# A change to a kernel

A Trainium2 kernel in raw Bass. Each change is traced through the code before it is run; then its result is given, and at the end why.

## The inputs

From the reference program:

~~~python
kernel_name = 'mk_conv_seq_d4_conv_nchw512_r2_6983b7'
~~~

The reference program's inputs, by name, type and shape:

~~~text
x: float32 [8, 256, 32, 32]
L0_conv_w_proj: float32 [256, 768]
L0_conv_b_proj: float32 [768]
L0_conv_w_out: float32 [256, 256]
L0_conv_b_out: float32 [256]
L1_conv_gn_w: float32 [256]
L1_conv_gn_b: float32 [256]
L1_conv_wq: float32 [256, 256]
L1_conv_bq: float32 [256]
L1_conv_wk: float32 [256, 256]
L1_conv_bk: float32 [256]
L1_conv_wv: float32 [256, 256]
L1_conv_bv: float32 [256]
L1_conv_wo: float32 [256, 256]
L1_conv_bo: float32 [256]
L2_conv_f_w: float32 [256, 256]
L2_conv_f_b: float32 [256]
L2_conv_g_w: float32 [256, 256]
L2_conv_g_b: float32 [256]
L2_conv_h_w: float32 [256, 256]
L2_conv_h_b: float32 [256]
L2_conv_o_w: float32 [256, 256]
L2_conv_o_b: float32 [256]
L3_conv_w_qk: float32 [256, 256]
L3_conv_b_qk: float32 [256]
L3_conv_w_v: float32 [256, 256]
L3_conv_b_v: float32 [256]
L3_conv_mix_weight: float32 [2, 32]
L3_conv_w_out: float32 [256, 256]
L3_conv_bn_weight: float32 [256]
L3_conv_bn_bias: float32 [256]
~~~

## The kernel

This version passes the check below. Parts that the changes do not touch are left out, as marked.

~~~python
from contextlib import ExitStack
import concourse.bass as bass
from concourse import mybir
F32 = mybir.dt.float32
F32R = mybir.dt.float32r
ALU = mybir.AluOpType
ACT = mybir.ActivationFunctionType
X = mybir.AxisListType.X
P = 128
B = 8
C = 256
N = 1024
CT = C // P
NT = N // P
HALF = N // 2
HEADS = 8
D = C // HEADS
G = P // D
NG = HEADS // G
# ... lines 20 to 45 stand in the diff
        s += [("s", layer, it) for it in range(NT)]
        s += [("v", layer, 0), ("v", layer, 1), ("m", layer)]
        for n in range(NT):
            s += [("st", layer, n)]
            s += [("pv", layer, n - 1)] if n else []
            s += [("den", layer, 0)] if n == NT // 2 else []
        s += [("pv", layer, NT - 1), ("den", layer, 1)]
# ... lines 53 to 65 stand in the diff
        s += [("qk_hi", layer, t, ct) for t in range(2) for ct in range(CT)]
        s += [("v_hi", layer, 0), ("v_hi", layer, 1)]
        for n in range(NT):
            s += [("exp_hi", layer, n), ("exp", layer, n)]
            s += [("pv_out", layer, 0)] if n == NT // 2 else []
        s += [("pv_out", layer, 1)]
    s += [("x3_hi", 0), ("x3_hi", 1), ("kt_exp", 0), ("kt_exp", 1), ("mix_exp",), ("g_hi", 0), ("g_hi", 1),
# ... lines 73 to 91 stand in the diff
        s += [("gn", k) for k in range(4)] if layer == 1 else []
        s += [("var", layer), ("newton", layer, 0), ("newton", layer, 1), ("newton", layer, 2)]
        s += [("scale", layer), ("offset", layer), ("shift", layer)] if layer == 1 else [("shift", layer)]
        for ct in range(CT):
# ... lines 96 to 109 left out
    s += [("mix", k) for k in range(4)] + [("mix_sum",), ("mix_rec",), ("mix_pi",)]
    s += [("g_lo", 0), ("g_lo", 1), ("smt_lo", 0), ("smt_lo", 1)]
# ... lines 112 to 118 stand in the diff
    def __init__(self, names):
        assert len(set(names)) == len(names)
        self.names, self.count, self.place = names, len(names), {n: k + 1 for k, n in enumerate(names)}
    def at(self, b, *name):
        return (b + 1) * self.count + self.place[name]
# ... lines 124 to 127 left out
    def one(self, *name):
        assert self.todo.pop(0) == name, name
        return 1
def last_reader(name):
    kind, rest = name[0], name[1:]
# ... lines 133 to 139 stand in the diff
        "kt": ("vector", "kt_in", *rest), "qv": ("vector", "qv_in"), "mt": ("vector", "kbar"),
        "g": ("vector", "g_lo", CT - 1), "smt": ("vector", "smt_lo", *rest), "z": ("scalar", "z_kept", *rest),
    }[kind]
def conv_seq_kernel(nc, x, L0_w_proj, L0_b_proj, L0_w_out, L0_b_out, L1_gn_w, L1_gn_b, L1_wq, L1_bq,
                    L1_wk, L1_bk, L1_wv, L1_bv, L1_wo, L1_bo, L2_f_w, L2_f_b, L2_g_w, L2_g_b, L2_h_w,
# ... lines 145 to 151 stand in the diff
    def leaver(b, *name):
        k = place[name]
        former = tiles[k - SLOTS] if k >= SLOTS else [n for n in tiles if slot(*n) == k][-1]
# ... lines 155 to 163 left out
    with ExitStack() as ctx:
        def sb(name, shape, dt=F32):
            return ctx.enter_context(nc.sbuf_tensor(name, shape, dt))
        def sem(name):
            return ctx.enter_context(nc.semaphore(name))
        def share(*uses):
            made = {}
            for use in uses[:-1]:
                with ExitStack() as short:
                    for name, shape, dt in use:
                        made[name] = short.enter_context(nc.sbuf_tensor(name, shape, dt))
            for name, shape, dt in uses[-1]:
                made[name] = sb(name, shape, dt)
            return made
        w0h = sb("w0h", [P, CT, 3, C], F32R)
        w0l = sb("w0l", [P, CT, 3, C], F32R)
        wo0h = sb("wo0h", [P, CT, C], F32R)
        wo0l = sb("wo0l", [P, CT, C], F32R)
# ... lines 182 to 184 left out
        ident = sb("ident", [P, P])
        ones = sb("ones", [P, P])
        ones_r = sb("ones_r", [P, P], F32R)
        gn_avg = sb("gn_avg", [P, P])
        heads_mask = sb("heads_mask", [P, P])
        mix_own = sb("mix_own", [P, P])
# ... lines 191 to 196 stand in the diff
        small = sb("small", [P, 128])
# ... lines 198 to 209 stand in the diff
        stage, p0, qk_r = shared["stage"], shared["p0"], shared["qk_r"]
        shared = share([("vh", [P, NT, C], F32R), ("vl", [P, NT, C], F32R), ("ph", [P, 2, N], F32R),
                        ("pl", [P, 2, N], F32R), ("p12", [P, 2, N], F32), ("tmp", [P, N], F32),
# ... lines 213 to 222 left out
        zin, xin3, fin, stack = (shared[n] for n in ("zin", "xin3", "fin", "stack"))
        tile = [ctx.enter_context(nc.psum_tensor(f"tile{k}", [P, N], F32)) for k in range(SLOTS)]
        pv = ctx.enter_context(nc.psum_tensor("pv", [P, N], F32))
        names = ["bq0", "bk0", "bv0", "bo0", "gnw", "gnb", "bq1", "bk1", "bv1", "bo1", "bq2", "bk2",
                 "bv2", "bo2", "b3", "bnw", "bnb", "bvo1", "bvo2", "scale", "shift", "bnscale", "bnshift"]
        def col(name, ct=None):
            k = 2 * names.index(name)
            return cols[:, k:k + 2] if ct is None else cols[:, k + ct:k + ct + 1]
# ... lines 231 to 242 left out
        weights_in = sem("weights_in"); vectors_in = sem("vectors_in"); consts_made = sem("consts_made")
        setup_tensor = sem("setup_tensor"); setup_scalar = sem("setup_scalar"); setup_vector = sem("setup_vector")
        tensor_done = sem("tensor_done"); scalar_done = sem("scalar_done")
# ... lines 246 to 256 stand in the diff
        block = ctx.enter_context(nc.Block())
        @block.sync
        def _(sp):
# ... lines 260 to 265 left out
            sp.dma_start(x_in[:], x_v[0]).then_inc(x_loaded, 16)
# ... lines 267 to 270 left out
            for name, v in (("bo0", L0_b_out), ("gnw", L1_gn_w), ("gnb", L1_gn_b), ("bq1", L1_bq),
                            ("bk1", L1_bk), ("bv1", L1_bv), ("bo1", L1_bo), ("bq2", L2_f_b), ("bk2", L2_g_b),
                            ("bv2", L2_h_b), ("bo2", L2_o_b), ("b3", L3_b_qk), ("bnw", L3_bn_w), ("bnb", L3_bn_b)):
                sp.dma_start(col(name), v.rearrange("(t p) -> p t", p=P)).then_inc(vectors_in, 16)
            for h in range(G):
                sp.dma_start(mixcol[D * h:D * h + D, :], L3_mix.rearrange("m d -> d m")).then_inc(vectors_in, 16)
            for k, v in enumerate((L3_b_qk, L3_b_v)):
                sp.dma_start(b3row[:, k * C:(k + 1) * C],
                             v.rearrange("(a n) -> a n", a=1).broadcast_to((P, C))).then_inc(vectors_in, 16)
            sp.wait_ge(setup_scalar, 19)
            sp.dma_start(w3f_dram, w3f[:]).then_inc(w3_kept, 16)
            sp.dma_start(wo3_dram, wo3[:]).then_inc(w3_kept, 16)
            sp.wait_ge(w3_kept, 32)
# ... lines 284 to 298 stand in the diff
                sp.dma_start(wo3[:], wo3_dram).then_inc(w3_back, 16)
                if not last:
                    sp.dma_start(x_in[:], x_v[b + 1]).then_inc(x_loaded, 16)
                sp.wait_ge(vector_done, vector.at(b, "x", 2, 1, 1))
                sp.dma_start(x3_dram[b], act[:]).then_inc(x3_stored, 16)
                sp.wait_ge(scalar_done, scalar.at(b, "z_kept", CT - 1))
                sp.dma_start(z_dram[b], zbuf[:]).then_inc(z_stored, 16)
# ... lines 306 to 308 left out
            sp.wait_ge(x3_stored, 16 * B)
# ... lines 310 to 325 left out
        def _(pool):
            pe = nc.gpsimd
            made = 0
            def note(ins):
                nonlocal made
                made += 1
                ins.then_inc(consts_made, 1)
                pool.wait_ge(consts_made, made)
# ... lines 334 to 344 left out
            for m, w in ((gn_avg, 8), (heads_mask, D)):
                v = m[:].rearrange("p (a w) -> p a w", w=w)
                note(pe.affine_select(out=v, in_=v, compare_op=ALU.is_ge, fill=0.0, base=0,
# ... lines 348 to 364 stand in the diff
                a5 = act[:].rearrange("p t (y c s) -> p t y c s", y=2 * POOLED, s=2)
                r5 = row_sum[:].rearrange("p t (y s) c -> p t y s c", s=2)
                x4 = xp[:].rearrange("p t (y c) -> p t y c", y=POOLED)
                pool.wait_ge(vector_done, vector.at(b, "x", 2, 1, 1))
                for k in range(5):
                    if k:
                        pool.wait_ge(pool_done, gps.at(b, "pool", k - 1, CT - 1))
# ... lines 372 to 382 left out
        def _(act_e):
            sc = nc.scalar
            ID = ACT.Identity
            def tile_wait(b, *name):
                act_e.wait_ge(tensor_done, tensor.at(b, *name))
                return tile[slot(*name)][:]
            act_e.wait_ge(weights_in, 16 * 13)
            w0 = stage[:, 0:3 * U].rearrange("p (t h s d) -> p t s h d", t=CT, h=HEADS, s=3)
            for ct in range(CT):
                for s in range(3):
# ... lines 393 to 399 stand in the diff
            for k, dst in enumerate((flat(wqk[1, "q", "h"]), flat(wqk[1, "k", "h"]), acc0[:, 0, 0:U],
                                     flat(wqk[2, "q", "h"]), flat(wqk[2, "k", "h"]), acc0[:, 1, 0:U],
                                     flat(w3h), None, flat(wo3))):
                act_e.wait_ge(setup_tensor, k + 1)
                src = tile[k % SLOTS][:, 0:U]
                src3 = src.rearrange("p (t n) -> p t n", t=CT)
                if k == 7:
                    sc.activation(w3f[:, :, C:], src3, ID).then_inc(setup_scalar, 1)
                else:
                    sc.activation(dst, src, ID).then_inc(setup_scalar, 1)
                if k == 6:
                    sc.activation(w3f[:, :, 0:C], src3, ID).then_inc(setup_scalar, 1)
            for k in range(2):
                act_e.wait_ge(setup_tensor, 10 + k)
                sc.activation(flat(wqk[1 + k, "v", "h"]), tile[k][:, 0:U], ID).then_inc(setup_scalar, 1)
            sc.activation(pairs[:, 46:47], ones[:, 0:1], ID).then_inc(scalar_done, scalar.count)
            with act_e.Fori(0, B) as b:
                scalar.start()
                act_e.wait_ge(x_loaded, 16 * b + 16)
                act_e.wait_ge(z_stored, 16 * b)
                act_e.wait_ge(x3_stored, 16 * b)
                act_e.wait_ge(pool_done, gps.before(b, "pool", 4, CT - 1))
                act_e.wait_ge(tensor_done, tensor.before(b, "z", CT - 1))
                for ct in range(CT):
                    sc.activation(xh[:, ct, :], x_in[:, ct, :], ID).then_inc(scalar_done, scalar.one("x_hi", ct))
# ... lines 425 to 472 stand in the diff
                        act_e.wait_ge(vector_done, vector.at(b, "x", 1, 1, 1))
                        for ct in range(CT):
                            sc.activation(side[:, 0, ct, :], act[:, ct, :], ID
                                          ).then_inc(scalar_done, scalar.one("feat_hi", ct))
                    act_e.wait_ge(vector_done, vector.at(b, "var", layer))
                    sc.activation(vln, veps, ACT.Ln).then_inc(scalar_done, scalar.one("ln", layer))
                    act_e.wait_ge(scalar_done, scalar.at(b, "ln", layer))
                    sc.activation(y0, vln, ACT.Exp, scale=-0.5).then_inc(scalar_done, scalar.one("inv_std", layer))
                    act_e.wait_ge(vector_done, vector.at(b, "shift", layer))
# ... lines 482 to 484 left out
                    for t in range(2):
                        for ct in range(CT):
                            sc.activation(qk_r[:, t, 0, ct, :], tile_wait(b, "qk", layer, t, ct), ID,
                                          bias=col(f"b{'qk'[t]}{layer}", ct)
# ... lines 489 to 493 left out
                        act_e.wait_ge(tensor_done, tensor.at(b, "pv", layer, 4 * half + 3))
# ... lines 495 to 500 left out
                            act_e.wait_ge(tensor_done, tensor.at(b, "pv", layer, n - 2))
# ... lines 502 to 543 left out
        def _(dve):
            ve = nc.vector
            TT, STT, TS = ve.tensor_tensor, ve.scalar_tensor_tensor, ve.tensor_scalar
# ... lines 547 to 555 left out
            for k, hi, lo in ((0, wqk[1, "q", "h"], wqk[1, "q", "l"]), (1, wqk[1, "k", "h"], wqk[1, "k", "l"]),
# ... lines 557 to 559 left out
                TT(flat(lo), tile[k % SLOTS][:, 0:U], f(flat(hi)), ALU.subtract).then_inc(setup_vector, 1)
            for k in range(2):
                dve.wait_ge(setup_scalar, 20 + k)
                TT(flat(wqk[1 + k, "v", "l"]), tile[k][:, 0:U], f(flat(wqk[1 + k, "v", "h"])), ALU.subtract
                   ).then_inc(setup_vector, 1)
            dve.wait_ge(setup_tensor, 12)
            dve.wait_ge(vectors_in, 16 * NVEC)
            for k in range(2):
                TT(col(f"bvo{k + 1}"), pv[:, 2 * k:2 * k + 2], col(f"bo{k + 1}"), ALU.add).then_inc(setup_vector, 1)
            for m in range(2):
# ... lines 570 to 575 stand in the diff
                vector.start()
                def own(*step):
                    dve.wait_ge(vector_done, vector.at(b, *step))
                def tile_wait(*name):
                    dve.wait_ge(tensor_done, tensor.at(b, *name))
                    return tile[slot(*name)]
                def scalar_wait(*step):
                    dve.wait_ge(scalar_done, scalar.at(b, *step))
                dve.wait_ge(tensor_done, tensor.before(b, "z", CT - 1))
                for ct in range(CT):
                    scalar_wait("x_hi", ct)
                    TT(xl[:, ct, :], x_in[:, ct, :], f(xh[:, ct, :]), ALU.subtract
                       ).then_inc(vector_done, vector.one("x_lo", ct))
                def qk0_lo(t, g):
                    scalar_wait("qk0_hi", t, g)
                    STT(qk_r[:, t, 1, g, :], tile[slot("qk0", t, g)][:], col(("bq0", "bk0")[t], g),
                        f(qk_r[:, t, 0, g, :]), ALU.add, ALU.subtract).then_inc(vector_done, vector.one("qk0_lo", t, g))
                def max0(g, h, it):
                    t = tile_wait("s0", g, h, it)
                    ve.tensor_reduce(maxima[:, h * NT + it:h * NT + it + 1], t[:], X, ALU.max
                                     ).then_inc(vector_done, vector.one("max0", g, h, it))
                def negate(key, heads, last):
# ... lines 598 to 600 left out
                    TS(hi, m3, -1.0, None, ALU.mult).then_inc(vector_done, vector.one("neg_hi", *key))
                    own("neg_hi", *key)
                    ve.tensor_copy(negmax[:, 0:heads, 0, :], f(hi)).then_inc(vector_done, vector.one("neg_copy", *key))
                    STT(negmax[:, 0:heads, 1, :], m3, -1.0, f(hi), ALU.mult, ALU.subtract
                        ).then_inc(vector_done, vector.one("neg_lo", *key))
                def spread(dst, src):
                    return TT(dst.rearrange("p (t n) -> p t n", t=NT),
                              src.rearrange("p (a n) -> p a n", a=1).broadcast_to((NMAX, NT, P)),
                              mask8[:].rearrange("p (t a) -> p t a", a=1).broadcast_to((NMAX, NT, P)), ALU.mult)
                def add0(g, jt, h):
                    scalar_wait("exp0", g, jt, h)
# ... lines 612 to 661 stand in the diff
                            ve.bn_stats(stats[:, ct, k, :], act[:, ct, k * HALF:(k + 1) * HALF]
                                        ).then_inc(vector_done, vector.one("stat", layer, 2 * ct + k))
                    own("stat", layer, 3)
                    ve.memset(pairs[:, 45:46], 0.0)
# ... lines 666 to 672 stand in the diff
                            TT(side[:, 1, ct, :], act[:, ct, :], f(side[:, 0, ct, :]), ALU.subtract
                               ).then_inc(vector_done, vector.one("feat_lo", ct))
                    statistics(layer)
                    own("mv", layer, 1)
                    if layer == 1:
                        t = tile_wait("gn", 0)
                        ve.tensor_copy(gmean, t[:, 0:2]).then_inc(vector_done, vector.one("gn", 0))
                        own("gn", 0)
                        TT(gdev, mv[:, :, 0], gmean, ALU.subtract).then_inc(vector_done, vector.one("gn", 1))
                        own("gn", 1)
                        TT(gsq, gdev, gdev, ALU.mult).then_inc(vector_done, vector.one("gn", 2))
# ... lines 684 to 738 left out
                    def reciprocal(half):
                        den = tile_wait("den", layer, half)
                        ve.reciprocal(den[:, 0:HALF], den[:, 0:HALF]).then_inc(vector_done, vector.one("rec", layer, half))
# ... lines 742 to 745 left out
                        TT(r3, r3, tile[slot("den", layer, half)][:, 0:HALF].rearrange("p (a n) -> p a n", a=1).broadcast_to((P, CT, HALF)),
                           ALU.mult).then_inc(vector_done, vector.one("out", layer, half))
# ... lines 748 to 764 left out
                                dve.wait_ge(tensor_done, tensor.at(b, "den", layer, 0))
# ... lines 766 to 856 left out
            for b in range(B):
                for ct in range(CT):
# ... lines 859 to 861 left out
                    TT(fin[:, b % 2, ct, :], zin[:, b % 2, ct, :], xin3[:, b % 2, ct, :], ALU.add).then_inc(bn_added, 1)
        @block.tensor
        def _(pe):
            mm = nc.tensor.matmul
            halves = [slice(0, HALF), slice(HALF, N)]
            def three(out, lhs, rhs, first=True, last=True):
                n, parts = len(lhs[0]), ((0, 0), (0, 1), (1, 0))
                for kt_ in range(n):
                    for m, (a, c) in enumerate(parts):
                        ins = mm(out, lhs[a][kt_], rhs[c][kt_], start=first and kt_ == 0 and m == 0,
# ... lines 872 to 878 stand in the diff
                    pe.wait_ge(setup_vector, (8, 9, 9, 10, 11, 11)[k - SLOTS])
                w = stage[:, (4 + k) * U:(5 + k) * U].rearrange("p (t n) -> p t n", t=CT)
# ... lines 881 to 886 left out
            pe.wait_ge(setup_vector, 12)
# ... lines 888 to 906 left out
            with pe.Fori(0, B) as b:
                tensor.start()
                def scalar_wait(*step):
                    pe.wait_ge(scalar_done, scalar.at(b, *step))
                def vector_wait(*step):
                    pe.wait_ge(vector_done, vector.at(b, *step))
                def free(*name):
                    engine, count = leaver(b, *name)
                    pe.wait_ge(scalar_done if engine == "scalar" else vector_done, count)
                    return tile[slot(*name)]
                kts = range(CT)
                def qk0(t, g):
                    o = free("qk0", t, g)
                    for s in halves:
                        ins = three(o[:, s], [[w[:, kt_, t, g * P:(g + 1) * P] for kt_ in kts] for w in (w0h, w0l)],
# ... lines 922 to 929 stand in the diff
                                 start=True, stop=True)
                    ins.then_inc(tensor_done, tensor.one("s0", g, h, it))
                def m0(g):
                    vector_wait("neg_lo", g)
                    o = free("m0", g)
                    for h in range(G):
                        ins = nc.tensor.transpose(o[0:NMAX, h * P:(h + 1) * P],
                                                  negmax[:, h].rearrange("p s t -> p (s t)"), ident[:])
                    ins.then_inc(tensor_done, tensor.one("m0", g))
# ... lines 939 to 944 stand in the diff
                                 start=True, stop=True)
                    ins.then_inc(tensor_done, tensor.one("st0", g, jt, h))
                def pv0(g, jt):
                    scalar_wait("exp0", g, jt, G - 1)
                    if jt == 0 and g == 1:
                        scalar_wait("pv0_out", 0)
                    for s in halves:
                        for h in range(G):
                            ins = mm(pv[D * h:D * h + D, s], v0[:, jt, g * P + D * h:g * P + D * h + D],
# ... lines 954 to 971 stand in the diff
                        ins = three(o[:, q * C:(q + 1) * C], [[v[:, kt_, i] for kt_ in kts] for v in (xh, xl)],
                                    [[w[:, kt_, 2, :] for kt_ in kts] for w in (w0h, w0l)])
# ... lines 974 to 1010 stand in the diff
                        mm(free("gn", 0)[:, 0:2], gn_avg[:], mv[:, :, 0], start=True, stop=True
                           ).then_inc(tensor_done, tensor.one("gn", 0))
                        vector_wait("gn", 3)
# ... lines 1014 to 1016 left out
                    vector_wait("norm_lo", layer, 1)
# ... lines 1018 to 1073 left out
                        ins.then_inc(tensor_done, tensor.one("pv", layer, n))
# ... lines 1075 to 1079 left out
                        ins.then_inc(tensor_done, tensor.one("den", layer, half))
# ... lines 1081 to 1158 left out
~~~

## The check

Each version is built for the chip and then run in the instruction-level simulator with its race detector on. The run must end, and the outputs must be finite and agree with the reference within bounds. A version can fail by a data race, a semaphore race, a deadlock, NaN or inf, wrong values, a read of memory that it has not written, or a refusal by the build. The simulator fills memory that was never written with NaN and refuses most reads of bytes that still belong to an earlier tile.

## Change 1, to the kernel above

~~~diff
--- before.py
+++ after.py
@@ -20,26 +20,32 @@
 IMAX = 96
 NMAX = 2 * NT
 K0 = IMAX + NMAX
+SEG = D // NT
 SLOTS = 3
 WIN = 16
 POOLED = 16
 N2 = POOLED * POOLED
+def adder(g, jt, h):
+    if jt in (0, NT - 1):
+        return None
+    on_pool = 2 + (jt % 2 == 0) if g == 0 else 1 + (jt % 2 == 0)
+    return "pool" if h < on_pool else "vector"
 def tensor_steps():
-    s = [("qk0", 0, 0), ("qk0", 1, 0), ("v0", 0), ("v0", 1)]
+    s = [("qk0", t, g) for g in range(NG) for t in range(2)]
     for h in range(G):
-        s += [("s0", 0, h, it) for it in range(NT)]
-        s += [("qk0", h, 1)] if h < 2 else []
+        s += [("s0", 0, h, it) for it in range(NT // 2)] + ([("v0", h - 1)] if h in (1, 2) else [])
+        s += [("s0", 0, h, it) for it in range(NT // 2, NT)]
     s += [("m0", 0)]
     for jt in range(NT):
-        s += [("st0", 0, jt, h) for h in range(G)]
-        s += [("pv0", 0, jt - 1)] if jt else []
-        s += [("s0", 1, *divmod(G * jt + k, NT)) for k in range(G)]
-    s += [("pv0", 0, NT - 1), ("m0", 1)]
+        for k in range(G):
+            s += [("st0", 0, jt, k), ("s0", 1, *divmod(G * jt + k, NT))]
+            s += [("pv0", 0, jt - 1)] if jt and k == 1 else []
+    s += [("m0", 1), ("pv0", 0, NT - 1), ("den0", 0)]
     for jt in range(NT):
         s += [("st0", 1, jt, h) for h in range(G)]
         s += [("pv0", 1, jt - 1)] if jt else []
-        s += [("den0", 0)] if jt == 1 else []
-    s += [("pv0", 1, NT - 1), ("den0", 1), ("out0", 0), ("out0", 1)]
+        s += [("ex0", 0), ("ex0+", 0)] if jt == 2 else []
+    s += [("den0", 1), ("pv0", 1, NT - 1), ("ex0", 1), ("ex0+", 1), ("out0", 0), ("out0", 1)]
     for layer in (1, 2):
         s += [("gn", 0), ("gn", 1)] if layer == 1 else []
         s += [("qk", layer, t, ct) for t in range(2) for ct in range(CT)]
@@ -53,13 +59,13 @@
     s += [("kt", 0), ("kt", 1), ("qv",), ("mt",), ("g",), ("smt", 0), ("smt", 1), ("z", 0), ("z", 1)]
     return s
 def scalar_steps():
-    s = [("x_hi", 0), ("x_hi", 1), ("qk0_hi", 0, 0), ("qk0_hi", 1, 0), ("v0_kept", 0), ("v0_kept", 1),
-         ("qk0_hi", 0, 1), ("qk0_hi", 1, 1)]
+    s = [("x_hi", 0), ("x_hi", 1)] + [("qk0_hi", t, g) for g in range(NG) for t in range(2)]
+    s += [("v0_kept", 0), ("v0_kept", 1)]
     s += [("exp0", 0, jt, h) for jt in range(NT) for h in range(G)] + [("pv0_out", 0)]
     for jt in range(NT):
-        s += [("res_hi", 0)] if jt == 5 else []
+        s += [("res_hi", 0, 0), ("res_hi", 0, 1)] if jt == 5 else []
         s += [("exp0", 1, jt, h) for h in range(G)]
-    s += [("pv0_out", 1), ("res_hi", 1)]
+    s += [("pv0_out", 1), ("res_hi", 1, 0), ("res_hi", 1, 1)]
     for layer in (1, 2):
         s += [("feat_hi", 0), ("feat_hi", 1)] if layer == 2 else []
         s += [("ln", layer), ("inv_std", layer), ("norm_hi", layer, 0), ("norm_hi", layer, 1)]
@@ -73,19 +79,26 @@
           ("smt_hi", 0), ("smt_hi", 1), ("z_kept", 0), ("z_kept", 1)]
     return s
 def vector_steps():
-    s = [("x_lo", 0), ("x_lo", 1), ("qk0_lo", 0, 0), ("qk0_lo", 1, 0)]
-    for h in range(G):
-        s += [("max0", 0, h, it) for it in range(NT)]
-        s += [("qk0_lo", h, 1)] if h < 2 else []
+    s = [("x_lo", 0), ("x_lo", 1)] + [("qk0_lo", t, g) for g in range(NG) for t in range(2)]
+    s += [("max0", 0, h, it) for h in range(G) for it in range(NT)]
     for g in range(NG):
         s += [("neg_hi", g), ("neg_copy", g), ("neg_lo", g)] + [("max_rows", g, h) for h in range(G)]
+        s += [("rec0", 0)] if g == 1 else []
         for jt in range(NT):
+            mine = [("add0", g, jt, h) for h in range(G) if adder(g, jt, h) == "vector"]
             if g == 0:
-                s += [("max0", 1, *divmod(G * jt + k, NT)) for k in range(G)]
+                for k in range(G):
+                    s += [("max0", 1, *divmod(G * jt + k, NT))]
+                    s += mine[k // 2:k // 2 + 1] if k % 2 else []
             else:
-                s += [("rec0", 0), ("res", 0)] if jt == 2 else [("res_lo", 0)] if jt == 6 else []
-            s += [("add0", g, jt, 2), ("add0", g, jt, 3)] if jt else []
-    s += [("rec0", 1), ("res", 1), ("res_lo", 1), ("x1", 0), ("x1", 1)]
+                s += mine
+            if g == 1:
+                s += [("rows0", 0, 0), ("rows0", 0, 1)] if jt == 1 else []
+                s += [("res", 0, 0), ("res", 0, 1)] if jt == 2 else []
+                s += [("res_lo", 0, 0), ("res_lo", 0, 1)] if jt == 5 else []
+    s += [("rec0", 1), ("rows0", 1, 0), ("rows0", 1, 1), ("res", 1, 0), ("res", 1, 1)]
+    s += [("res_lo", 1, 0), ("res_lo", 1, 1)]
+    s += [("x1", k, ct) for k in range(2) for ct in range(CT)]
     for layer in (1, 2):
         s += [("feat_lo", 0), ("feat_lo", 1)] if layer == 2 else []
         s += [("stat", layer, k) for k in range(4)] + [("mv", layer, 0), ("mv", layer, 1)]
@@ -112,7 +125,7 @@
     s += [("z_stat", ct, k) for ct in range(CT) for k in range(2)]
     return s
 def pool_steps():
-    s = [("add0", g, jt, h) for g in range(NG) for jt in range(1, NT) for h in range(2)]
+    s = [("add0", g, jt, h) for g in range(NG) for jt in range(1, NT) for h in range(G) if adder(g, jt, h) == "pool"]
     s += [("pool", k, ct) for k in range(5) for ct in range(CT)]
     return s
 class Steps:
@@ -133,7 +146,8 @@
     return {
         "qk0": ("vector", "qk0_lo", *rest), "v0": ("scalar", "v0_kept", *rest),
         "s0": ("vector", "max0", *rest), "m0": ("vector", "max_rows", *rest, G - 1),
-        "st0": ("scalar", "exp0", *rest), "den0": ("vector", "res", *rest), "out0": ("vector", "x1", *rest),
+        "st0": ("scalar", "exp0", *rest), "den0": ("vector", "rec0", *rest),
+        "ex0": ("vector", "res", *rest, 1), "out0": ("vector", "x1", *rest, CT - 1),
         "gn": ("vector", "gn", 0) if rest == (0,) else ("vector", "var", 1),
         "qk": ("vector", "qk_lo", *rest), "s": ("vector", "max", *rest), "v": ("vector", "v_lo", *rest),
         "m": ("vector", "max_in", *rest), "st": ("scalar", "exp", *rest), "den": ("vector", "out", *rest),
@@ -145,7 +159,7 @@
                     L2_h_b, L2_o_w, L2_o_b, L3_w_qk, L3_b_qk, L3_w_v, L3_b_v, L3_mix, L3_w_out,
                     L3_bn_w, L3_bn_b, out):
     tensor, scalar, vector, gps = (Steps(f()) for f in (tensor_steps, scalar_steps, vector_steps, pool_steps))
-    tiles = [n for n in tensor.names if not n[0].startswith("pv")]
+    tiles = [n for n in tensor.names if not n[0].startswith("pv") and not n[0].endswith("+")]
     place = {n: k for k, n in enumerate(tiles)}
     def slot(*name):
         return place[name] % SLOTS
@@ -191,6 +205,8 @@
         mix_other = sb("mix_other", [P, P])
         mixcol = sb("mixcol", [P, 2])
         mask8 = sb("mask8", [NMAX, NT])
+        segment = sb("segment", [P, 2 * D - SEG])
+        seg_own = sb("seg_own", [P, NT])
         cols = sb("cols", [P, 48])
         b3row = sb("b3row", [P, 2 * C])
         pool_w = sb("pool_w", [P, POOLED, POOLED])
@@ -198,12 +214,15 @@
         max_in = sb("max_in", [P, N], F32R)
         bn_rows = sb("bn_rows", [P, CT, 2 * B, 6])
         raw = sb("raw", [P, N])
+        rec0 = sb("rec0", [P, P])
         act = sb("act", [P, CT, N])
         shared = share([("x_in", [P, CT, N], F32)], [("v0", [P, NT, C], F32)])
         x_in, v0 = shared["x_in"], shared["v0"]
         shared = share([("xh", [P, CT, N], F32R), ("xl", [P, CT, N], F32R)], [("acc0", [P, G, N], F32)])
         xh, xl, acc0 = shared["xh"], shared["xl"], shared["acc0"]
-        side = sb("side", [P, 2, CT, N], F32R)
+        shared = share([("side_front", [P, 3 * N], F32), ("rows0", [P, NT, P], F32)],
+                       [("side", [P, 2, CT, N], F32R)])
+        side, rows0 = shared["side"], shared["rows0"]
         shared = share([("stage", [P, 32 * C], F32)],
                        [("p0", [P, 2, G, N], F32)],
                        [("qk_r", [P, 2, 2, CT, N], F32R)])
@@ -246,11 +265,11 @@
         vector_done = sem("vector_done"); pool_done = sem("pool_done")
         w3_kept = sem("w3_kept"); w3_back = sem("w3_back")
         x_loaded = sem("x_loaded"); act_loaded = sem("act_loaded")
-        stacked = [sem(f"stacked{g}") for g in range(NG)]
+        stacked = [[sem(f"stacked{g}{h}") for h in range(G)] for g in range(NG)]
+        key_ones_in = sem("key_ones_in")
         x3_stored = sem("x3_stored"); z_stored = sem("z_stored")
         bn_in = [sem("bn_in0"), sem("bn_in1")]; bn_steps = sem("bn_steps"); bn_scaled = sem("bn_scaled")
         bn_added = sem("bn_added"); stored = [sem("stored0"), sem("stored1")]
-        STACK_DMAS = 2 * G * 3 + 1
         NVEC = 3 * G + 14 + G + 2
         U = CT * C
         ctx.enter_context(nc.allow_non_contiguous_dma(reason="vectors of a few hundred elements"))
@@ -284,15 +303,15 @@
             def batch(b, last):
                 for g in range(NG):
                     sp.wait_ge(vector_done, vector.at(b, "qk0_lo", 1, g))
-                    for t, parts in enumerate(((0, 0, 1), (0, 1, 0))):
-                        for h in range(G):
-                            for k, part in enumerate(parts):
-                                sp.dma_start(stack[D * k:D * k + D, t, g, h, :].bitcast(F32),
-                                             qk_r[D * h:D * h + D, t, part, g, :].bitcast(F32)
-                                             ).then_inc(stacked[g], 16)
-                    sp.dma_start(stack[IMAX:K0, 1, g].rearrange("p h (a n) -> p (h a) n", n=P).bitcast(F32),
-                                 ones[0:NMAX, :].rearrange("p (a n) -> p a n", a=1)
-                                 .broadcast_to((NMAX, G * N // P, P))).then_inc(stacked[g], 16)
+                    parts = qk_r[:].rearrange("p t s c n -> p (t s) c n")
+                    for h in range(G):
+                        for k, pair in enumerate((slice(0, 4, 2), slice(0, 4, 3), slice(1, 3))):
+                            sp.dma_start(stack[D * k:D * k + D, :, g, h, :].bitcast(F32),
+                                         parts[D * h:D * h + D, pair, g, :].bitcast(F32)
+                                         ).then_inc(stacked[g][h], 16)
+                sp.dma_start(stack[IMAX:K0, 1].rearrange("p g h (a n) -> p (g h a) n", n=P).bitcast(F32),
+                             ones[0:NMAX, :].rearrange("p (a n) -> p a n", a=1)
+                             .broadcast_to((NMAX, NG * G * N // P, P))).then_inc(key_ones_in, 16)
                 sp.dma_start(act[:], x_v[b]).then_inc(act_loaded, 16)
                 sp.wait_ge(tensor_done, tensor.at(b, "pv0", 1, NT - 1))
                 sp.dma_start(w3f[:], w3f_dram).then_inc(w3_back, 16)
@@ -348,17 +367,24 @@
                                       pattern=[[-w, P // w], [0, w]], channel_multiplier=1))
                 note(pe.affine_select(out=v, in_=v, compare_op=ALU.is_ge, fill=0.0, base=w - 1,
                                       pattern=[[w, P // w], [0, w]], channel_multiplier=-1))
+            note(pe.memset(segment[:], 0.0))
+            note(pe.memset(segment[:, D - SEG:D], 1.0))
             pe.memset(win_r[:, 0:1], 1.0).then_inc(pool_done, gps.count)
             with pool.Fori(0, B) as b:
                 gps.start()
                 for g in range(NG):
-                    for jt in range(1, NT):
-                        for h in range(2):
+                    for jt in range(1, NT - 1):
+                        for h in range(G):
+                            if adder(g, jt, h) != "pool":
+                                continue
                             pool.wait_ge(scalar_done, scalar.at(b, "exp0", g, jt, h))
                             if g == 1 and jt == 1:
                                 pool.wait_ge(tensor_done, tensor.at(b, "den0", 0))
                             if jt > 1:
-                                pool.wait_ge(pool_done, gps.at(b, "add0", g, jt - 1, h))
+                                if adder(g, jt - 1, h) == "pool":
+                                    pool.wait_ge(pool_done, gps.at(b, "add0", g, jt - 1, h))
+                                else:
+                                    pool.wait_ge(vector_done, vector.at(b, "add0", g, jt - 1, h))
                             first = p0[:, 0, h, :] if jt == 1 else acc0[:, h, :]
                             pe.tensor_tensor(acc0[:, h, :], first, p0[:, jt % 2, h, :], ALU.add
                                              ).then_inc(pool_done, gps.one("add0", g, jt, h))
@@ -393,7 +419,7 @@
                     sc.activation(w0h[:, ct, s, :].rearrange("p (h d) -> p h d", h=HEADS), w0[:, ct, s], ID
                                   ).then_inc(setup_scalar, 1)
             sc.activation(wo0h[:].rearrange("p t n -> p (t n)"), stage[:, 3 * U:4 * U], ID).then_inc(setup_scalar, 1)
-            act_e.wait_ge(consts_made, 14)
+            act_e.wait_ge(consts_made, 16)
             sc.activation(ones_r[:], ones[:], ID).then_inc(setup_scalar, 1)
             sc.activation(max_in[:], raw[:], ID).then_inc(setup_scalar, 1)
             flat = lambda w: w[:].rearrange("p t n -> p (t n)")
@@ -425,48 +451,48 @@
                 def qk0_hi(t, g):
                     sc.activation(qk_r[:, t, 0, g, :], tile_wait(b, "qk0", t, g), ID, bias=col(("bq0", "bk0")[t], g)
                                   ).then_inc(scalar_done, scalar.one("qk0_hi", t, g))
-                qk0_hi(0, 0)
-                qk0_hi(1, 0)
+                for g in range(NG):
+                    for t in range(2):
+                        qk0_hi(t, g)
                 act_e.wait_ge(vector_done, vector.at(b, "x_lo", 1))
                 for k in range(2):
                     sc.activation(v0[:, 4 * k:4 * k + 4, :].rearrange("p t n -> p (t n)"), tile_wait(b, "v0", k), ID
                                   ).then_inc(scalar_done, scalar.one("v0_kept", k))
-                qk0_hi(0, 1)
-                qk0_hi(1, 1)
+                def summed(g, jt, h):
+                    if jt == NT - 1:
+                        act_e.wait_ge(tensor_done, tensor.at(b, "den0", g))
+                    elif adder(g, max(jt, 1), h) == "pool":
+                        act_e.wait_ge(pool_done, gps.at(b, "add0", g, max(jt, 1), h))
+                    else:
+                        act_e.wait_ge(vector_done, vector.at(b, "add0", g, max(jt, 1), h))
                 def exp0(g, jt, h):
                     if jt >= 2:
                         act_e.wait_ge(tensor_done, tensor.at(b, "pv0", g, jt - 2))
-                        summed = max(jt - 2, 1)
+                        summed(g, jt - 2, h)
                     elif g == 1:
                         act_e.wait_ge(tensor_done, tensor.at(b, "pv0", 0, NT - 2 + jt))
-                        summed = NT - 2 + jt
-                    if jt >= 2 or g == 1:
-                        of = g if jt >= 2 else 0
-                        if h < 2:
-                            act_e.wait_ge(pool_done, gps.at(b, "add0", of, summed, h))
-                        else:
-                            act_e.wait_ge(vector_done, vector.at(b, "add0", of, summed, h))
+                        summed(0, NT - 2 + jt, h)
                     sc.activation(p0[:, jt % 2, h, :], tile_wait(b, "st0", g, jt, h), ACT.Exp, scale=float(D) ** -0.5
                                   ).then_inc(scalar_done, scalar.one("exp0", g, jt, h))
-                def pv0_out(g):
-                    act_e.wait_ge(tensor_done, tensor.at(b, "pv0", g, NT - 1))
-                    if g == 1:
-                        act_e.wait_ge(vector_done, vector.at(b, "res_lo", 0))
-                    sc.activation(raw[:], pv[:], ID).then_inc(scalar_done, scalar.one("pv0_out", g))
                 def res_hi(g):
-                    act_e.wait_ge(vector_done, vector.at(b, "res", g))
-                    sc.activation(side[:, 0, g, :], raw[:], ID, bias=col("bv0", g)
-                                  ).then_inc(scalar_done, scalar.one("res_hi", g))
+                    for k in range(2):
+                        act_e.wait_ge(vector_done, vector.at(b, "res", g, k))
+                        s = slice(k * HALF, (k + 1) * HALF)
+                        sc.activation(side[:, 0, g, s], raw[:, s], ID, bias=col("bv0", g)
+                                      ).then_inc(scalar_done, scalar.one("res_hi", g, k))
                 for g in range(NG):
                     if g == 0:
-                        for s in stacked:
-                            act_e.wait_ge(s, 16 * STACK_DMAS * b + 16 * STACK_DMAS)
+                        for s in stacked[0] + stacked[1]:
+                            act_e.wait_ge(s, 48 * b + 48)
                     for jt in range(NT):
                         if g == 1 and jt == 5:
                             res_hi(0)
                         for h in range(G):
                             exp0(g, jt, h)
-                    pv0_out(g)
+                    act_e.wait_ge(tensor_done, tensor.at(b, "pv0", g, NT - 1))
+                    if g == 1:
+                        act_e.wait_ge(vector_done, vector.at(b, "res_lo", 0, 1))
+                    sc.activation(raw[:], pv[:], ID).then_inc(scalar_done, scalar.one("pv0_out", g))
                 res_hi(1)
                 for layer in (1, 2):
                     if layer == 2:
@@ -570,6 +596,11 @@
                 for dst, src in ((mix_own, m), (mix_other, 1 - m)):
                     v = lambda w: w[:].rearrange("p (h m e) -> p m h e", h=G, m=2)[:, m]
                     TS(v(dst), v(heads_mask), mixcol[:, src:src + 1], None, ALU.mult).then_inc(setup_vector, 1)
+            first_rows = ident[:].rearrange("p (h t e) -> p h t e", h=G, e=SEG)[:, :, :, 0]
+            TT(seg_own[:], first_rows[:, 0], first_rows[:, 1], ALU.add).then_inc(setup_vector, 1)
+            for h in range(2, G):
+                dve.wait_ge(setup_vector, 19 + h)
+                TT(seg_own[:], seg_own[:], first_rows[:, h], ALU.add).then_inc(setup_vector, 1)
             TT(mask8[:], ident[0:NMAX, 0:NT], ident[0:NMAX, NT:NMAX], ALU.add).then_inc(setup_vector, 1)
             ve.memset(pairs[:, 47:48], 1.0).then_inc(vector_done, vector.count)
             with dve.Fori(0, B) as b:
@@ -612,50 +643,76 @@
                     if g == 1 and jt == 1:
                         dve.wait_ge(tensor_done, tensor.at(b, "den0", 0))
                     if jt > 1:
-                        own("add0", g, jt - 1, h)
+                        if adder(g, jt - 1, h) == "vector":
+                            own("add0", g, jt - 1, h)
+                        else:
+                            dve.wait_ge(pool_done, gps.at(b, "add0", g, jt - 1, h))
                     first = p0[:, 0, h, :] if jt == 1 else acc0[:, h, :]
                     TT(acc0[:, h, :], first, p0[:, jt % 2, h, :], ALU.add).then_inc(vector_done, vector.one("add0", g, jt, h))
+                def inverse0(g):
+                    den = tile_wait("den0", g)
+                    ve.reciprocal(rec0[:], den[:, 0:P]).then_inc(vector_done, vector.one("rec0", g))
+                def inverse_rows(g):
+                    own("rec0", g)
+                    for k in range(2):
+                        t = slice(k * NT // 2, (k + 1) * NT // 2)
+                        TT(rows0[:, t, :], rec0[:].rearrange("p (a n) -> p a n", a=1).broadcast_to((P, NT // 2, P)),
+                           seg_own[:, t].rearrange("p (t a) -> p t a", a=1).broadcast_to((P, NT // 2, P)), ALU.mult
+                           ).then_inc(vector_done, vector.one("rows0", g, k))
                 def normalise0(g):
-                    den = tile_wait("den0", g)
-                    ve.reciprocal(den[:], den[:]).then_inc(vector_done, vector.one("rec0", g))
-                    own("rec0", g)
                     scalar_wait("pv0_out", g)
-                    TT(raw[:], raw[:], den[:], ALU.mult).then_inc(vector_done, vector.one("res", g))
+                    for k, name in enumerate(("ex0", "ex0+")):
+                        dve.wait_ge(tensor_done, tensor.at(b, name, g))
+                        s = slice(k * HALF, (k + 1) * HALF)
+                        TT(raw[:, s], raw[:, s], tile[slot("ex0", g)][:, s], ALU.mult
+                           ).then_inc(vector_done, vector.one("res", g, k))
                 def res_lo(g):
-                    scalar_wait("res_hi", g)
-                    STT(side[:, 1, g, :], raw[:], col("bv0", g), f(side[:, 0, g, :]), ALU.add, ALU.subtract
-                        ).then_inc(vector_done, vector.one("res_lo", g))
-                qk0_lo(0, 0)
-                qk0_lo(1, 0)
+                    for k in range(2):
+                        scalar_wait("res_hi", g, k)
+                        s = slice(k * HALF, (k + 1) * HALF)
+                        STT(side[:, 1, g, s], raw[:, s], col("bv0", g), f(side[:, 0, g, s]), ALU.add, ALU.subtract
+                            ).then_inc(vector_done, vector.one("res_lo", g, k))
+                for g in range(NG):
+                    for t in range(2):
+                        qk0_lo(t, g)
                 for h in range(G):
                     for it in range(NT):
                         max0(0, h, it)
-                    if h < 2:
-                        qk0_lo(h, 1)
                 for g in range(NG):
                     negate((g,), G, ("max0", g, G - 1, NT - 1))
                     t = tile_wait("m0", g)
                     for h in range(G):
                         spread(stack[IMAX:K0, 0, g, h, :], t[0:NMAX, h * P:(h + 1) * P]
                                ).then_inc(vector_done, vector.one("max_rows", g, h))
+                    if g == 1:
+                        inverse0(0)
                     for jt in range(NT):
+                        mine = [h for h in range(G) if adder(g, jt, h) == "vector"]
                         if g == 0:
                             for k in range(G):
                                 max0(1, *divmod(G * jt + k, NT))
-                        elif jt == 2:
-                            normalise0(0)
-                        elif jt == 6:
-                            res_lo(0)
-                        if jt:
-                            add0(g, jt, 2)
-                            add0(g, jt, 3)
+                                for h in mine[k // 2:k // 2 + 1] if k % 2 else []:
+                                    add0(g, jt, h)
+                        else:
+                            for h in mine:
+                                add0(g, jt, h)
+                            if jt == 1:
+                                inverse_rows(0)
+                            elif jt == 2:
+                                normalise0(0)
+                            elif jt == 5:
+                                res_lo(0)
+                inverse0(1)
+                inverse_rows(1)
                 normalise0(1)
                 res_lo(1)
                 dve.wait_ge(act_loaded, 16 * b + 16)
-                for ct in range(CT):
-                    t = tile_wait("out0", ct)
-                    STT(act[:, ct, :], t[:], col("bo0", ct), act[:, ct, :], ALU.add, ALU.add
-                        ).then_inc(vector_done, vector.one("x1", ct))
+                for k in range(2):
+                    t = tile_wait("out0", k)
+                    for ct in range(CT):
+                        a = act[:, ct, k * HALF:(k + 1) * HALF]
+                        STT(a, t[:, ct * HALF:(ct + 1) * HALF], col("bo0", ct), a, ALU.add, ALU.add
+                            ).then_inc(vector_done, vector.one("x1", k, ct))
                 def statistics(layer):
                     for ct in range(CT):
                         for k in range(2):
@@ -666,7 +723,7 @@
                     for ct in range(CT):
                         ve.bn_aggr(mv[:, ct, :], stats[:, ct]).then_inc(vector_done, vector.one("mv", layer, ct))
                 for layer in (1, 2):
-                    own(*(("x1", 1) if layer == 1 else ("x", 1, 1, 1)))
+                    own(*(("x1", 1, 1) if layer == 1 else ("x", 1, 1, 1)))
                     if layer == 2:
                         for ct in range(CT):
                             scalar_wait("feat_hi", ct)
@@ -872,7 +929,7 @@
                                  stop=last and kt_ == n - 1 and m == 2)
                 return ins
             pe.wait_ge(weights_in, 16 * 13)
-            pe.wait_ge(consts_made, 14)
+            pe.wait_ge(consts_made, 16)
             for k in range(9):
                 if k >= SLOTS:
                     pe.wait_ge(setup_scalar, 10 + k - SLOTS)
@@ -922,8 +979,8 @@
                                     [[v[:, kt_, s] for kt_ in kts] for v in (xh, xl)])
                     ins.then_inc(tensor_done, tensor.one("qk0", t, g))
                 def s0(g, h, it):
-                    if h == 0 and it == 0:
-                        pe.wait_ge(stacked[g], 16 * STACK_DMAS * b + 16 * STACK_DMAS)
+                    if it == 0:
+                        pe.wait_ge(stacked[g][h], 48 * b + 48)
                     o = free("s0", g, h, it)
                     for s in halves:
                         ins = mm(o[:, s], stack[0:IMAX, 0, g, h, it * P:(it + 1) * P], stack[0:IMAX, 1, g, h, s],
@@ -939,6 +996,8 @@
                 def st0(g, jt, h):
                     if jt == 0:
                         vector_wait("max_rows", g, h)
+                        if g == 0 and h == 0:
+                            pe.wait_ge(key_ones_in, 16 * b + 16)
                     o = free("st0", g, jt, h)
                     for s in halves:
                         ins = mm(o[:, s], stack[0:K0, 1, g, h, jt * P:(jt + 1) * P], stack[0:K0, 0, g, h, s],
@@ -954,18 +1013,33 @@
                                      p0[:, jt % 2, h, s], start=jt == 0, stop=jt == NT - 1)
                     ins.then_inc(tensor_done, tensor.one("pv0", g, jt))
                 def den0(g):
-                    pe.wait_ge(pool_done, gps.at(b, "add0", g, NT - 1, 1))
-                    vector_wait("add0", g, NT - 1, G - 1)
+                    for h in range(G):
+                        if adder(g, NT - 2, h) == "pool":
+                            pe.wait_ge(pool_done, gps.at(b, "add0", g, NT - 2, h))
+                        else:
+                            vector_wait("add0", g, NT - 2, h)
+                    scalar_wait("exp0", g, NT - 1, G - 1)
                     o = free("den0", g)
-                    for s in halves:
-                        for h in range(G):
-                            ins = mm(o[D * h:D * h + D, s], ones[:, 0:D], acc0[:, h, s], start=True, stop=True)
+                    for q in range(NT):
+                        seg = segment[:, D - SEG - SEG * q:2 * D - SEG - SEG * q]
+                        i = slice(q * P, (q + 1) * P)
+                        for k, src in enumerate((acc0, p0[:, (NT - 1) % 2])):
+                            for h in range(G):
+                                ins = mm(o[D * h:D * h + D, 0:P], seg, src[:, h, i],
+                                         start=q == 0 and k == 0, stop=q == NT - 1 and k == 1)
                     ins.then_inc(tensor_done, tensor.one("den0", g))
+                def ex0(g):
+                    o = free("ex0", g)
+                    for k, name in enumerate(("ex0", "ex0+")):
+                        vector_wait("rows0", g, k)
+                        mm(o[:, halves[k]], heads_mask[:], rows0[:, k * NT // 2:(k + 1) * NT // 2, :],
+                           start=True, stop=True).then_inc(tensor_done, tensor.one(name, g))
                 scalar_wait("x_hi", CT - 1)
                 vector_wait("x_lo", CT - 1)
-                qk0(0, 0)
-                qk0(1, 0)
-                for k in range(2):
+                for g in range(NG):
+                    for t in range(2):
+                        qk0(t, g)
+                def v0_tile(k):
                     o = free("v0", k)
                     for q in range(4):
                         i = slice((4 * k + q) * P, (4 * k + q + 1) * P)
@@ -974,37 +1048,37 @@
                     ins.then_inc(tensor_done, tensor.one("v0", k))
                 for h in range(G):
                     for it in range(NT):
+                        if it == NT // 2 and h in (1, 2):
+                            v0_tile(h - 1)
                         s0(0, h, it)
-                    if h < 2:
-                        qk0(h, 1)
                 m0(0)
                 for jt in range(NT):
-                    for h in range(G):
-                        st0(0, jt, h)
-                    if jt:
-                        pv0(0, jt - 1)
                     for k in range(G):
+                        st0(0, jt, k)
                         s0(1, *divmod(G * jt + k, NT))
+                        if jt and k == 1:
+                            pv0(0, jt - 1)
+                m0(1)
                 pv0(0, NT - 1)
-                m0(1)
+                den0(0)
                 for jt in range(NT):
                     for h in range(G):
                         st0(1, jt, h)
                     if jt:
                         pv0(1, jt - 1)
-                    if jt == 1:
-                        den0(0)
+                    if jt == 2:
+                        ex0(0)
+                den0(1)
                 pv0(1, NT - 1)
-                den0(1)
-                for g in range(NG):
-                    scalar_wait("res_hi", g)
-                    vector_wait("res_lo", g)
-                for ct in range(CT):
-                    o = free("out0", ct)
-                    for s in halves:
-                        ins = three(o[:, s], [[w[:, kt_, ct * P:(ct + 1) * P] for kt_ in kts] for w in (wo0h, wo0l)],
-                                    [[side[:, part, kt_, s] for kt_ in kts] for part in range(2)])
-                    ins.then_inc(tensor_done, tensor.one("out0", ct))
+                ex0(1)
+                for k in range(2):
+                    scalar_wait("res_hi", 1, k)
+                    vector_wait("res_lo", 1, k)
+                    o = free("out0", k)
+                    for ct in range(CT):
+                        ins = three(o[:, halves[ct]], [[w[:, kt_, ct * P:(ct + 1) * P] for kt_ in kts] for w in (wo0h, wo0l)],
+                                    [[side[:, part, kt_, halves[k]] for kt_ in kts] for part in range(2)])
+                    ins.then_inc(tensor_done, tensor.one("out0", k))
                 for layer in (1, 2):
                     if layer == 1:
                         vector_wait("mv", 1, 1)
~~~

### Trace

1. Hunks in order.
 - Constants and `adder`: `SEG`=32/8=4. Adds of head h at key tile jt go to Pool or VectorE. Step lists are rewritten, with new tile `ex0` and step `ex0+`.
 - `last_reader`, `tiles`: `den0`→`rec0`, `ex0`→`res(g,1)`, `out0`→`x1(k,1)`; `+` names get no slot.
 - Allocation: `segment` [128,60], `seg_own` [128,8], `rec0` [128,128]; `rows0` shares bytes with `side`.
 - Semaphores: `stacked[g][h]`, `key_ones_in`.
 - SP: stack loads in three pair DMAs per head, and one ones DMA.
 - Pool: two memsets (`consts_made` 16) and adds chosen by `adder`.
 - ScalarE: `summed`, split `res_hi`. VectorE: `seg_own` setup, `inverse0`, `inverse_rows`, split `res`/`res_lo`, `x1` by half.
 - TensorE: reordered issue, segmented `den0`, `ex0`, `out0` by half.

2. Adder table. For g=0, Pool takes 2 heads at odd jt and 3 at even; for g=1 it takes 1 and 2. jt 0 and 7 give None. Pool code runs `range(1, NT - 1)` and the list runs `range(1, NT)` filtered on "pool", so both give jt 1..6. VectorE g=0: `mine[k // 2:k // 2 + 1] if k % 2` emits mine[0] after k=1 and mine[1] after k=3, in list and code alike. The other `one` orders agree: scalar qk0 in (g,t) order, then v0, exps, `res_hi(0,*)` at jt 5; tensor `m0(1)`, `pv0(0,7)`, `den0(0)`, and `ex0` at jt 2.

3. Is the sum chain ordered across engines? Head 2, g=0: jt=1 on VectorE, jt=2 on Pool, which waits `vector.at(b, "add0", g, jt - 1, h)`; jt=3 on VectorE waits `gps.at(...)`. Each add also waits its own `exp0`. Every handover is on a semaphore.

4. Can `exp0` overwrite p0 too early? jt=2 waits `pv0(g,0)` and, through `max(jt, 1)`, the jt=1 add that reads both p0 halves. A middle trip, jt=5, waits `pv0(g,3)` and add 3. For g=1 jt=0, add (0,6,h); for jt=1, `summed(0, 7, h)` waits `den0(0)`, the reader of `p0[:, 1]`. The first acc0 write of g=1 also waits `den0(0)`.

5. Does VectorE at g=0 deadlock? Tiles alternate st(jt,0), s(4jt), st(jt,1), s(4jt+1), st(jt,2), s(4jt+2), st(jt,3). With three slots, st(jt,2) displaces s(4jt) and st(jt,3) displaces s(4jt+1). VectorE has done both maxima before the add placed after k=1, which needs at most exp(jt,3). s(4jt+2) displaces st(jt,1), freed by ScalarE. The circle does not close.

6. g=1 slots: s31, m0(1), den0(0), st(1,0,0)…; st(1,0,2) displaces den0(0) and waits `rec0(0)`, which VectorE runs right after `max_rows(1,3)`. `ex0(0)` follows st(1,2,3) and pv0(1,1); its `rows0(0)` wait needs only adds of jt=1. st(1,3,2) displaces ex0 and waits `res(0,1)`, run at VectorE jt=2 after adds of jt=2, whose st0 tiles were issued before ex0. At the end, out0(1) displaces den0(1), and ex0(1) displaces st(1,7,2). No cycle.

7. Is the new denominator right? `segment` has ones in columns 28..31. For q=0 the slice is 28:60, ones at 0..3; for q=3, 16:48, ones at 12..15; for q=7, 0:32, ones at 28..31. So partition 32h+4q+r receives head h, query block q. Two sources add keys 0..6 (acc0) and 7 (`p0[:, 1]`). The only start per head is q=0,k=0. The four heads sit in four quadrants, and the Trainium skill's PSUM page says groups in different quadrants of one bank are independent. All 128 rows by 128 columns are written, so `rec0` reads no stale word.

8. `seg_own[p,t]` is 1 where p%32=4t. `rows0[p,t,n]=rec0[p,n]*seg_own[p,t]`; `heads_mask` sums within a head, so ex0 at column 128t+n is rec0 of row 32h+4t: 1/den of that query. Moving operand [128,4,128] has 512 elements against 512 output columns, one bank; inputs are fp32 SBUF. Values agree.

9. Does `setup_vector` 19+h order the in-place sums? TensorE's waits (8,9,9,10,11,11) and 12 place lo parts of k=0,1,3,4,6 at 8 to 12. Two v parts give 14, bvo 16, four mix products 20, and the first `seg_own` 21. h=2 waits 21 and h=3 waits 22: exact. The loop's tail is left out; the shown waits support this count.

10. `rows0` overlay: `side_front` takes 3072 words and rows0 1024, so rows0 is `side[:, 1, 1]`. `res_hi(0)`, `res_lo(0)` and `res_hi(1)` stay in the first three quarters. Only `res_lo(1)` overwrites it, after `normalise0(1)` waited `ex0+` of g=1. `rows0(1)` follows the same wait for g=0. Previous-batch readers of `side` precede this batch's tensor work. `rec0` is rewritten by `inverse0(1)` after later `own` waits, e.g. add0(1,3,2) on add0(1,2,2).

11. Stack DMAs: flattened (t s) is q-hi 0, q-lo 1, k-hi 2, k-lo 3. Slices 0:4:2, 0:4:3, 1:3 give (qh,kh), (qh,kl), (ql,kh), matching the removed (0,0,1)/(0,1,0). Three DMAs make 48 per head; s0 waits `48 * b + 48`, and exp0, which reuses qk_r's bytes, waits all eight. The ones DMA covers 2·4·1024/128=64 blocks and is waited at st0(0,0,0); s0 reads only rows 0:96. All waits take the full count, as the Trainium skill's DMA page requires. Next-batch increments come after the waiters moved on.

12. Moved v0: its reads of xh/xl precede st0, so acc0's adds, behind exp0, follow. v0_kept waits `x_lo(1)` before covering x_in. `act` loads after qk0_lo(1,1), behind this batch's x_hi, which waited x3_stored and pool_done.

13. `ex0`/`ex0+` land in separate banks of one tile; `res(g,0)` reads the first while the second is written. out0(k) is announced after both of its halves, and x1 reads columns ct·512 for act half k. `pv0_out(1)` waits `res_lo(0,1)` before rewriting raw.

14. The new tensors hold 240+32+512=784 bytes a partition; the total cannot be formed from the printed lines. `segment` is covered by `consts_made` 16 on TensorE.

15. No fault was found on any printed path. The riskiest access is `rows0` lying in `side`; it closes on `dve.wait_ge(tensor_done, tensor.at(b, name, g))` ahead of `res_lo(1)`. What remains is the unseen space total and the builder's view of the three-dimensional operands. The forecast is a pass.

Verdict before the run: it passes the check (chance of passing: 80 in 100).

### Result

The version passed the check.

## Why change 1 passed

A near version failed with a data race:

~~~text
RaceCondition: Single-core race (core 0)
READ(seg_own) without proper synchronization with prior op WRITE(seg_own) which is DVE instruction #28, but this READ is only synchronized with DVE instructions through #27.
Prior Instruction I-1500 : DVE TensorTensor out=[dt.float32@seg_own_set+7:[[8, 128], [1, 1]]] in=[dt.float32@ident_set+28:[[128, 128], [1, 1]], dt.float32@ident_set+60:[[128, 128], [1, 1]]] op=AluOpType.add  update:S[setup_vector]++1
[cut]
~~~

From that version to this one (the hunks that bear on the fault; 5 others are left out):

~~~diff
--- before.py
+++ after.py
@@ -596,12 +597,9 @@
                     v = lambda w: w[:].rearrange("p (h m e) -> p m h e", h=G, m=2)[:, m]
                     TS(v(dst), v(heads_mask), mixcol[:, src:src + 1], None, ALU.mult).then_inc(setup_vector, 1)
-            for q in range(NT):
-                TT(seg_own[:, q:q + 1], ident[:, SEG * q:SEG * q + 1], ident[:, D + SEG * q:D + SEG * q + 1], ALU.add
-                   ).then_inc(setup_vector, 1)
-            dve.wait_ge(setup_vector, 27)
-            for k in (2, 3):
-                src = ident[:, k * D:(k + 1) * D].rearrange("p (t e) -> p t e", e=SEG)[:, :, 0]
-                TT(seg_own[:], seg_own[:], src, ALU.add).then_inc(setup_vector, 1)
-                dve.wait_ge(setup_vector, 26 + k)
+            first_rows = ident[:].rearrange("p (h t e) -> p h t e", h=G, e=SEG)[:, :, :, 0]
+            TT(seg_own[:], first_rows[:, 0], first_rows[:, 1], ALU.add).then_inc(setup_vector, 1)
+            for h in range(2, G):
+                dve.wait_ge(setup_vector, 19 + h)
+                TT(seg_own[:], seg_own[:], first_rows[:, h], ALU.add).then_inc(setup_vector, 1)
             TT(mask8[:], ident[0:NMAX, 0:NT], ident[0:NMAX, NT:NMAX], ALU.add).then_inc(setup_vector, 1)
             ve.memset(pairs[:, 47:48], 1.0).then_inc(vector_done, vector.count)
~~~

The most breakable place is the chained sum into `seg_own`, where each add after the first reads what VectorE wrote just before. `dve.wait_ge(setup_vector, 19 + h)` keeps it right. Twenty `setup_vector` increments come first: seven in left-out lines (the waits starting at 8 imply them), five low parts ending at 12, two v parts, two `bvo` sums and four mix products. The first `seg_own` add is therefore 21. Head 2 waits 21 and head 3 waits 22, each the exact count of the previous add.

The near version wrote `seg_own` in eight column adds, 21 to 28, but waited `dve.wait_ge(setup_vector, 27)`. Its message names the write of `seg_own_set+7` from `ident_set+28` and `ident_set+60`. That is the q=7 add, "DVE instruction #28", with the read "only synchronized with DVE instructions through #27". The reader is likely the k=2 `TT(seg_own[:], seg_own[:], src, ALU.add)`, since the message does not print it.

The rule, from the message and from the Trainium skill's VectorE page, is that program order on VectorE does not cover a read after a write; where a wait is to order the two, it must cover the last writer. This version has one first add instead of eight, and its waits match. The chip behaviour of the near version was not run.

The trace in hindsight. The forecast was right. Step 9 decided it: 12, 14, 16, 20, then 21 and 22. It rested partly on left-out setup lines; the message confirms it, since eight column adds ending at #28 put 20 before them.

Step 10 is false where it says "Only `res_lo(1)` overwrites it": `TT(side[:, 1, ct, :], act[:, ct, :], ...)`, the layer 2 `feat_lo`, also writes `side[:, 1, 1]` at ct=1. That comes after `normalise0(1)` in the same VectorE stream, so nothing breaks.

The slots, slices, 48 per head and 64 blocks recount correctly. The result settles step 15's open doubts, the space total and the three-dimensional operands, for the builder and simulator only.

To carry over. When a change adds same-engine adds that read the previous result, count every earlier increment of the semaphore and check that the wait equals the number of the last writer. One short leaves the last write unordered.
